# A change to a kernel

A Trainium2 kernel in raw Bass. Each change is traced through the code before it is run; then its result is given, and at the end why.

## The inputs

From the reference program:

~~~python
kernel_name = 'mk_seq_postln_d2_jaxref_r4_9a4b2d'
~~~

The reference program's inputs, by name, type and shape:

~~~text
L0_attn_x: float32 [2, 2048, 256]
L0_attn_rms1_w: float32 [256]
L0_attn_rms2_w: float32 [256]
L0_attn_in_proj_w: float32 [1024, 256]
L0_attn_conv_w: float32 [512, 4]
L0_attn_conv_b: float32 [512]
L0_attn_x_proj_w: float32 [48, 512]
L0_attn_dt_proj_w: float32 [512, 16]
L0_attn_dt_proj_b: float32 [512]
L0_attn_A_log: float32 [512, 16]
L0_attn_D_skip: float32 [512]
L0_attn_out_proj_w: float32 [256, 512]
L0_attn_fc1_w: float32 [512, 256]
L0_attn_fc1_b: float32 [512]
L0_attn_fc2_w: float32 [512, 512]
L0_attn_fc2_b: float32 [512]
L0_attn_fc3_w: float32 [256, 512]
L0_attn_fc3_b: float32 [256]
L0_ffn_Wr: float32 [256, 8]
L0_ffn_Wg: float32 [8, 256, 128]
L0_ffn_Wu: float32 [8, 256, 128]
L0_ffn_Wd: float32 [8, 128, 256]
L0_ffn_Sg: float32 [256, 256]
L0_ffn_Su: float32 [256, 256]
L0_ffn_Sd: float32 [256, 256]
L0_ffn_expert_bias: float32 [8]
L1_attn_Wq: float32 [256, 256]
L1_attn_Wk: float32 [256, 256]
L1_attn_Wv: float32 [256, 256]
L1_attn_Wo: float32 [256, 256]
L1_ffn_ln_g: float32 [256]
L1_ffn_ln_b: float32 [256]
L1_ffn_w_qkv_l: float32 [256, 1536]
L1_ffn_w_out_l: float32 [512, 256]
L1_ffn_null_q: float32 [256]
L1_ffn_rt_q: float32 [1, 256]
L1_ffn_rt_kv: float32 [1, 256]
L1_ffn_rms_g: float32 [256]
L1_ffn_w_q_h: float32 [256, 512]
L1_ffn_w_kv_h: float32 [256, 8, 128]
L1_ffn_null_kv: float32 [2, 8, 64]
L1_ffn_w_out_h: float32 [512, 256]
~~~

## The kernel

This version passes the check below. Parts that the changes do not touch are left out, as marked.

~~~python
import math
from contextlib import ExitStack
import concourse.bass as bass
from concourse import mybir
F32 = mybir.dt.float32
BF16 = mybir.dt.bfloat16
F32R = mybir.dt.float32r
I32 = mybir.dt.int32
U32 = mybir.dt.uint32
ALU = mybir.AluOpType
ACT = mybir.ActivationFunctionType
AXX = mybir.AxisListType.X
P = 128
# ... lines 14 to 18 left out
GT = 4
# ... lines 20 to 33 left out
    def chain(self, ins):
        self.then(ins)
        self.wait()
# ... lines 37 to 45 left out
    def sb(self, name, shape, dt=F32):
        return self.ctx.enter_context(self.nc.sbuf_tensor(f"{self.tag}_{name}", shape, dt))
# ... lines 48 to 84 left out
        A = Alloc(nc, ctx, "co")
# ... lines 86 to 109 left out
    st.chain(v.tensor_tensor(out=rest, in0=src, in1=dst[0:rows, :], op=ALU.subtract))
    st.then(v.tensor_copy(dst[32:32 + rows, :], rest))
    st.chain(v.tensor_copy(part, rest))
    st.chain(v.tensor_tensor(out=rest, in0=rest, in1=part, op=ALU.subtract))
# ... lines 114 to 116 left out
    st.chain(v.tensor_tensor(out=mv[:, :, 0], in0=mv[:, :, 0], in1=mv[:, :, 0], op=ALU.mult))
    st.chain(v.tensor_tensor(out=mv[:, :, 0], in0=mv[:, :, 0], in1=mv[:, :, 1], op=ALU.add))
    return v.tensor_scalar(mv[:, :, 1], mv[:, :, 0], RMS_EPS, None, ALU.add)
def mamba_phase(nc, X, K, I):
    with ExitStack() as ctx:
        A = Alloc(nc, ctx, "ma")
# ... lines 123 to 156 left out
        bank = [A.ps(f"bank{k}") for k in range(2)]
        S = {n: A.sem(n) for n in (
            "x_first", "x_rest", "w_in", "a_exp", "ln_one", "a_neg", "made", "diags", "front", "scan", "tail",
            "var1", "rstd1_done", "xs1_full", "turned1", "xT1_full", "halo", "u_proj", "u_out", "conv_done", "u_full", "dbc_done", "dbc_out",
            "bc_parts", "dt_raw", "ramp_out", "dt_abs", "ex_done", "w_done", "rest_done", "log_done",
            "dt_done", "wdt_done", "bc_ready", "b_spread", "c_spread", "decay_done", "c_copied", "drive_done", "scan_done", "read_done", "joined", "read_used",
            "gated", "mixed", "x1_full", "x1_added", "z_proj", "z_out", "var2", "rstd2_done", "xs2_full", "turned2", "xT2_full",
# ... lines 164 to 247 left out
        def _(pe):
# ... lines 249 to 347 left out
            def body(i, tail, front):
                def spread(n, rows, bank_, free, name):
# ... lines 350 to 419 left out
        def _(act):
# ... lines 421 to 427 left out
            def turned(name, gain, i):
                for hh in range(DH):
                    act.wait_ge(S["turned" + name], DH * i + hh + 1)
                    a.activation(xT[:, hh, :], bank[hh][:, :], ACT.Copy, scale=gain[:, hh:hh + 1]).then_inc(S[f"xT{name}_full"], 1)
            def projected(f):
                act.wait_ge(S["halo"], f + 1)
                for m in range(MB):
                    act.wait_ge(S["u_proj"], MB * f + m + 1)
                    a.activation(ubuf[:, m, CONV - 1:], bank[m % 2][:, :], ACT.Copy).then_inc(S["u_out"], 1)
# ... lines 437 to 458 left out
            def mixed(i, k):
                    act.wait_ge(S["mixed"], 2 * i + k + 1)
                    a.activation(xs[:, 2 * k:2 * k + 2, :], bank[k][:, :].rearrange("p (j d) -> p j d", d=D), ACT.Copy).then_inc(S["x1_full"], 1)
# ... lines 462 to 465 left out
            def rows_out(f):
                act.wait_ge(S["dbc_done"], f + 1)
                a.activation(dbc, bank[0][0:48, :], ACT.Copy).then_inc(S["dbc_out"], 1)
# ... lines 469 to 478 left out
            def body(i, tail, front):
# ... lines 480 to 485 left out
                def copies(n):
# ... lines 487 to 489 left out
                    a.activation(cs[n % 2][:, :], spread_c[:, :], ACT.Copy).then_inc(S["c_copied"], 1)
# ... lines 491 to 550 left out
        def _(dve):
# ... lines 552 to 682 left out
            for m in range(MB):
                v.tensor_scalar(diag_skip[:, m, :], K["ident"][:, :], skip[:, m:m + 1], None, ALU.mult).then_inc(S["diags"], 1)
# ... lines 685 to 702 left out
E = 8
# ... lines 704 to 706 left out
def moe_phase(nc, X, K, Wr, Wg, Wu, Wd, Sg, Su, Sd, expert_bias):
    with ExitStack() as ctx:
        A = Alloc(nc, ctx, "moe")
# ... lines 710 to 718 left out
        rank = A.sb("rank", [P, GT, E])
# ... lines 720 to 726 left out
        lg, spread = A.ps("lg"), A.ps("spread")
        sems = ("w_in", "ready", "xg_full", "turned", "xT_full", "logits", "routing", "splitting", "norming", "gap", "halves", "weights",
                "rwT_turned", "gated", "upped", "silued", "spreaded", "h_done", "out_done", "var", "rstd_done", "y_done", "tanh", "w_high", "w_split", "x_high", "x_split", "h_full", "h_high", "h_split", "h_rounded", "x_rounded", "w_rounded")
        S = {n: A.sem(n) for n in sems}
# ... lines 731 to 755 left out
        def _(pool):
# ... lines 757 to 759 left out
            def fetch(i):
                nc.gpsimd.tensor_copy(xg[:, :, :], X[:, bass.ds(i * GT, GT), :]).then_inc(S["xg_full"], 1)
# ... lines 762 to 791 left out
                        t = nc.tensor.transpose(gate[hh][:, j * P:(j + 1) * P], xg[:, j, hh * P:(hh + 1) * P], K["ident"][:, :])
# ... lines 793 to 819 left out
                            t = nc.tensor.transpose(spread[0:E, j * P:(j + 1) * P], rw[:, j, :], K["ident"][:, :])
# ... lines 821 to 853 left out
        def _(act):
            def turned(i):
                for hh in range(DH):
                    act.wait_ge(S["turned"], DH * i + hh + 1)
                    nc.scalar.activation(xT[:, hh, :], gate[hh][:, :], ACT.Copy).then_inc(S["xT_full"], 1)
# ... lines 859 to 869 left out
            def rounded(i, n):
                act.wait_ge(S["h_high"], UNITS * i + n + 1)
                nc.scalar.activation(h2[0][:, order[n], :], raw[:, n % 2, :], ACT.Copy).then_inc(S["h_rounded"], 1)
            def x_rounded(i):
                for hh in range(DH):
                    act.wait_ge(S["x_high"], DH * i + hh + 1)
                    nc.scalar.activation(x2[0][:, hh, :], xraw[:, hh, :], ACT.Copy).then_inc(S["x_rounded"], 1)
            nc.scalar.preload_act_table_set("silu_and_others")
            def weights_rounded(ks):
                for k in ks:
                    act.wait_ge(S["w_high"], k + 1)
                    nc.scalar.activation(PIECES[k][1], raw[:, k % 2, :], ACT.Copy).then_inc(S["w_rounded"], 1)
# ... lines 882 to 893 left out
        def _(dve):
            v = nc.vector
            def routing(i):
# ... lines 897 to 910 left out
                v.tensor_tensor(out=km[:, :], in0=m1[:, :], in1=m2[:, :], op=ALU.subtract).then_inc(S["gap"], 1)
# ... lines 912 to 918 left out
            def unit(i, n):
# ... lines 920 to 926 left out
                if u < E:
                    dve.wait_ge(S["spreaded"], E * i + u + 1)
                    v.tensor_tensor(out=now, in0=now, in1=spread[:, :], op=ALU.mult).then_inc(S["h_done"], 1)
# ... lines 930 to 954 left out
            def body(i, first_, last):
# ... lines 956 to 973 left out
                for b in range(2):
# ... lines 975 to 977 left out
                    v.tensor_tensor(out=y[:, 2 * b:2 * b + 2, :], in0=turn[b][:, :].rearrange("p (j d) -> p j d", d=D),
                                    in1=X[:, bass.ds(i * GT + 2 * b, 2), :], op=ALU.add).then_inc(S["y_done"], 1)
# ... lines 980 to 997 left out
HW = 512
HT = HW // P
# ... lines 1000 to 1002 left out
def banded_phase(nc, X, K, tag, W, heads, scale, shift, valid, norm=None, add=None, out=None):
# ... lines 1004 to 1014 left out
    with ExitStack() as ctx:
        A = Alloc(nc, ctx, tag)
# ... lines 1017 to 1031 left out
        nmax, sums, inv = ([A.sb(f"{n}{k}", [P, heads]) for k in range(2)] for n in ("nmax", "sums", "inv"))
# ... lines 1033 to 1038 left out
        bank = [A.ps(f"bank{k}") for k in range(8)]
        score, turned, outT = bank[0:4], bank[4:6], bank[6:8]
        S = {n: A.sem(n) for n in (
            "w_in", "made", "xs_full", "turned", "xT_full", "proj", "proj_out", "v_done", "v_out", "halo", "var", "rstd_done",
            "q_copied", "v_copied", "masked", "scored", "maxed", "exped", "inverted", "scaled", "prob_turned", "probT_full", "outT_done",
            "mixed_full", "out_done", "y_done", "x_done", "picks", "picked0", "picked1",
            "var1", "rstd1_done", "last", "kept", "stored", "started", "groups")}
# ... lines 1046 to 1058 left out
        MIX, PROJECT, ADD, WRITE = (1, 3, 4, 6) if twin else (1, 2, 2, 3)
# ... lines 1060 to 1074 left out
        def _(pool):
# ... lines 1076 to 1098 left out
            def prepare(b, cc, k, half=0):
# ... lines 1100 to 1103 left out
                if add:
                    g.tensor_copy(pick[k][:, :], add[1][:, bass.ds(c, 1)]).then_inc(S["picks"], 1)
# ... lines 1106 to 1117 left out
                g.tensor_copy(vs[k][:, :, :], V[:, bass.ds(cc, 2), :]).then_inc(S["v_copied"], 1)
            def gather(k):
                if add:
                    g.indirect_dma_start(out=picked[k][:, :], out_offset=None, in_=add[0],
                                         in_offset=bass.IndirectOffsetOnAxis(ap=pick[k][:, 0:1], axis=0)).then_inc(S[f"picked{k}"], 16)
# ... lines 1123 to 1147 left out
        def _(pe):
# ... lines 1149 to 1159 left out
            def scores(b, c, k, p, first=False):
                j = k * pairs + p
                n = b * CHUNKS + c
                pe.wait_ge(S["exped"], n * pairs + (0 if first else p - 3))
                if p == 0:
                    pe.wait_ge(S["q_copied"], n + 1)
                    pe.wait_ge(S["masked"], n + 1)
                t.matmul(score[j % 4][:, :], identb[:, :], mask[k][:, :].unsqueeze(1).to_broadcast([P, 2, KEYS]),
                         start=True, stop=False)
                for a in range(2):
                    ins = t.matmul(score[j % 4][:, a * KEYS:(a + 1) * KEYS], qs[k][:, head(p, a), :],
                                   KT[:, key_block(p, a), bass.ds(c * P, KEYS)], start=False, stop=(a == 1))
                ins.then_inc(S["scored"], 1)
# ... lines 1173 to 1185 left out
            def mixes(b, c, k, p):
                j = k * pairs + p
                n = b * CHUNKS + c
                pe.wait_ge(S["probT_full"], n * pairs + p + 1)
                if p == 0:
                    pe.wait_ge(S["y_done"], n - 1) if k else pe.wait_ge(S["y_done"], b * CHUNKS + before(c))
                    pe.wait_ge(S["v_copied"], n + 1)
                base, m = base_of(p), block_of(p, 0)
                for a in range(1 if twin else 2):
                    for kt in range(2):
                        h = p if twin else head(p, a)
                        ins = t.matmul(outT[k][base:base + rows, (m + a) * P:(m + a + (2 if twin else 1)) * P], vs[k][:, kt, h * rows:(h + 1) * rows],
                                       probT[j % 2][:, 2 * kt:2 * kt + 2, :].rearrange("p a q -> p (a q)") if twin else probT[j % 2][:, 2 * kt + a, :],
                                       start=(kt == 0), stop=(kt == 1), tile_position=(0, base))
                ins.then_inc(S["outT_done"], 1)
            before = lambda c: c - 1 if not isinstance(c, int) or c else 0
            def project(n, k):
                pe.wait_ge(S["mixed_full"], n + 1)
# ... lines 1204 to 1251 left out
        def _(act):
            a_ = nc.scalar
            act.wait_ge(S["w_in"], LOADED)
            act.wait_ge(S["made"], made_steps[0])
            def exps(n, k, p, first):
                j = k * pairs + p
                act.wait_ge(S["maxed"], n * pairs + p + 1)
# ... lines 1259 to 1262 left out
                for a in range(2):
                    h = head(p, a)
                    ins = a_.activation(prob[j % 4][:, a, :], score[j % 4][:, a * KEYS:(a + 1) * KEYS], ACT.Exp,
                                        bias=nmax[k][:, h:h + 1], accum_out=sums[k][:, h:h + 1])
                ins.then_inc(S["exped"], 1)
            def scales(n, k, p):
                act.wait_ge(S["inverted"], n * pairs + p + 1)
                for a in range(2):
                    h = head(p, a)
                    now = prob[(k * pairs + p) % 4][:, a, :]
                    ins = a_.activation(now, now, ACT.Copy, scale=inv[k][:, h:h + 1])
# ... lines 1274 to 1283 left out
            with act.Fori(0, BATCH) as b:
                with act.Fori(0, SGROUPS) as s:
# ... lines 1286 to 1288 left out
                    for hh in range(DH):
                        act.wait_ge(S["turned"], DH * i + hh + 1)
                        dst = xT[:, hh, halo:halo + GN]
                        if norm:
                            ins = a_.activation(dst, bank[hh][:, :], ACT.Identity, scale=gain[:, hh:hh + 1], bias=bias[:, hh:hh + 1])
                        else:
                            ins = a_.activation(dst, bank[hh][:, :], ACT.Copy)
                        ins.then_inc(S["xT_full"], 1)
                    for m in range(2 * KB):
                        act.wait_ge(S["proj"], 2 * KB * i + m + 1)
                        if m >= KB:
                            a_.activation(KT[:, m - KB, bass.ds(s * GN + shift, GN)], bank[2 + m % 2][:, :], ACT.Copy).then_inc(S["proj_out"], 1)
                        else:
                            a_.activation(QT[:, m, bass.ds(s * GN, GN)], bank[2 + m % 2][:, :], ACT.Copy).then_inc(S["proj_out"], 1)
                body(b, 0, True, False)
                with act.Fori(1, BODIES - 1) as c2:
# ... lines 1305 to 1309 left out
        def _(dve):
# ... lines 1311 to 1317 left out
            both = lambda p: slice(head(p, 0), head(p, 1) + 1, head(p, 1) - head(p, 0))
            def maxes(n, k, p, first=False):
# ... lines 1320 to 1324 left out
                v.tensor_reduce(nmax[k][:, hs], score[j % 4][:, :].rearrange("p (a j) -> p a j", j=KEYS), AXX, ALU.max,
                                negate=True).then_inc(S["maxed"], 1)
# ... lines 1327 to 1335 left out
            def invert(n, k, p):
                dve.wait_ge(S["exped"], n * pairs + p + 1)
                v.reciprocal(inv[k][:, both(p)], sums[k][:, both(p)]).then_inc(S["inverted"], 1)
                if not twin:
                    dve.wait_ge(S["inverted"], n * pairs + p + 1)
                    for a in range(2):
                        h = head(p, a)
                        now = prob[(k * pairs + p) % 4][:, a, :]
                        ins = v.tensor_scalar(now, now, inv[k][:, h:h + 1], None, ALU.mult)
                    ins.then_inc(S["scaled"], 1)
            def mix(n, k):
                dve.wait_ge(S["outT_done"], (n + 1) * pairs)
                blocks = outT[k][:, :].rearrange("p (m q) -> p m q", q=P)
                if not twin:
                    v.tensor_copy(mixed[:, :, :], blocks).then_inc(S["mixed_full"], 1)
                    return
                v.tensor_scalar(other[:, :, :], blocks[:, 1::2, :], keep[:, 1:2], None, ALU.mult).then_inc(S["last"], 1)
                dve.wait_ge(S["last"], n + 1)
                v.scalar_tensor_tensor(out=mixed[:, :, :], in0=blocks[:, 0::2, :], scalar=keep[:, 0:1], in1=other[:, :, :],
                                       op0=ALU.mult, op1=ALU.add).then_inc(S["mixed_full"], 1)
            ENDS = 4 if add else 3
            def adds(b, c, n, k):
                st = Steps(dve, S["started"], ENDS, n)
                xc = X[:, bass.ds(n, 1), :].rearrange("p a d -> p (a d)")
# ... lines 1360 to 1368 left out
            def writes(n):
                xc = X[:, bass.ds(n, 1), :].rearrange("p a d -> p (a d)")
                dve.wait_ge(S["rstd1_done"], n + 1)
                v.tensor_scalar(xc, y[:, :], mv1[:, 0, 0:1], rstd1[:, 0:1], ALU.subtract, ALU.mult).then_inc(S["x_done"], 1)
# ... lines 1373 to 1393 left out
            with dve.Fori(0, BATCH) as b:
                if halo:
                    v.memset(xT[:, :, 0:halo], 0.0).then_inc(S["halo"], 1)
                with dve.Fori(0, SGROUPS) as s:
# ... lines 1398 to 1400 left out
                    if norm:
                        xj = lambda j: X[:, bass.ds(i * GT + j, 1), :].rearrange("p a d -> p (a d)")
# ... lines 1403 to 1405 left out
                        for j in range(GT):
                            ins = v.tensor_scalar(xs[:, j, :], xj(j), mv[:, j, 0:1], rstd[:, j:j + 1], ALU.subtract, ALU.mult)
                    else:
                        ins = v.tensor_copy(xs[:, :, :], X[:, bass.ds(i * GT, GT), :])
                    ins.then_inc(S["xs_full"], 1)
                    for j in range(VGROUP):
                        dve.wait_ge(S["v_done"], b * VOUT + s * VGROUP + j + 1)
                        v.tensor_copy(V[:, bass.ds(s * GT + j * VB + (0 if halo else 1), VB), :],
# ... lines 1414 to 1424 left out
                with dve.Fori(1, BODIES - 1) as c2:
# ... lines 1426 to 1433 left out
        made.chain(g.affine_select(out=band[:, :], in_=band[:, :], compare_op=ALU.is_ge, fill=-BIG, base=-1,
                                   pattern=[[1, KEYS]], channel_multiplier=-1))
        made.chain(g.affine_select(out=band[:, :], in_=band[:, :], compare_op=ALU.is_ge, fill=-BIG, base=P,
                                   pattern=[[-1, KEYS]], channel_multiplier=1))
    W = {n: I["L1_attn_W" + n] for n in "qkvo"}
    banded_phase(nc, X, K, "sw", W, heads=16, scale=0.25, shift=P, valid=valid)
LH, DHD = 8, 64
NQ, NKV = 256, 512
QT_, KVT = NQ // P, NKV // P
K_EFF = [min(n * 9 / 8, SEQ) for n in (NQ, NKV)]
ITERS = 50
UNROLL = 7
DT = 8
BT = SEQ // P
PROBLEMS = 2 * BATCH
ROUTES = ((0, QT_), (1, QT_), (2, KVT), (3, KVT))
RANKED = BATCH * (QT_ + KVT)
# ... lines 1451 to 1456 stand in the diff
    with ExitStack() as ctx:
        A = Alloc(nc, ctx, "ro")
        rt = A.sb("rt", [P, 2, D])
        prod = [A.sb(f"prod{k}", [P, DT, D]) for k in range(2)]
        s, d, ex = A.sb("s", [P, PROBLEMS, T]), A.sb("d", [P, PROBLEMS, T]), A.sb("ex", [P, PROBLEMS, T])
# ... lines 1462 to 1464 left out
        ones, before = A.sb("ones", [P, P]), A.sb("before", [P, P])
        kneg = A.sb("kneg", [P, PROBLEMS, 4])
        base = A.sb("base", [P, PROBLEMS, T])
        go_on = A.sb("go_on", [P, PROBLEMS, T])
        iota, ptok = A.sb("iota", [P, NKV]), A.sb("ptok", [P, 1])
        score, key = A.sb("score", [P, PROBLEMS, T]), A.sb("key", [P, PROBLEMS, T])
        digit = A.sb("digit", [P, 4], U32)
        cand, kept, cut = A.sb("cand", [P, PROBLEMS, 4]), A.sb("kept", [P, PROBLEMS, 4]), A.sb("cut", [P, PROBLEMS])
        less = A.sb("less", [P, PROBLEMS * 4, T])
        lt, eq, sel, incl, rank = (A.sb(n, [P, PROBLEMS, T]) for n in ("lt", "eq", "sel", "incl", "rank"))
# ... lines 1475 to 1481 stand in the diff
        S = {n: A.sem(n) for n in ("loaded", "weighed", "summed_up", "spilled", "made", "dve", "maxed", "max_turned", "max_diag", "max_spread", "shifted", "exped",
                                   "summed", "totalled", "logged", "low", "scored", "counted", "tallied", "flagged", "placed", "ties",
                                   "chosen", "vals_full", "hot_full", "hot_used", "listed", "rows_full", "gathered")}
        xd = R["xd"]
        block = ctx.enter_context(nc.Block())
# ... lines 1487 to 1496 left out
        def _(pool):
# ... lines 1498 to 1504 left out
            for r in range(2):
                half = slice(r * BATCH, (r + 1) * BATCH)
                made.then(g.memset(kneg[:, half, :], -(NQ, NKV)[r] / P))
# ... lines 1508 to 1515 left out
            made.chain(g.iota(iota[:, :], pattern=[[1, NKV]], base=0, channel_multiplier=0, allow_small_or_imprecise_dtypes=True))
            made.chain(g.iota(ptok[:, :], pattern=[[0, 1]], base=0, channel_multiplier=1, allow_small_or_imprecise_dtypes=True))
            for q in range(PROBLEMS):
                made.chain(g.tensor_copy(vals[:, q, :, 3], ptok[:, :].to_broadcast([P, T])))
                made.chain(g.iota(vals[:, q, :, 4], pattern=[[P, T]], base=q % BATCH * SEQ, channel_multiplier=0,
# ... lines 1521 to 1523 left out
            for q, blocks in ROUTES:
                for blk in range(blocks):
                    n = SLOT(q, blk)
                    pool.wait_ge(S["rows_full"], PROBLEMS)
                    g.indirect_dma_start(out=R["x"][:, n, :], out_offset=None, in_=xd,
                                         in_offset=bass.IndirectOffsetOnAxis(ap=rows[:, n:n + 1], axis=0)).then_inc(S["gathered"], 16)
            pool.wait_ge(S["gathered"], 16 * RANKED)
        @block.tensor
        def _(pe):
            t = nc.tensor
            pe.wait_ge(S["made"], made_steps[0])
            pe.wait_ge(S["maxed"], 1)
            t.transpose(small[0:PROBLEMS, 0:P], part[:, :], K["ident"][:, :]).then_inc(S["max_turned"], 1)
            pe.wait_ge(S["max_diag"], 1)
            t.matmul(small[:, 0:PROBLEMS], ones[0:PROBLEMS, :], diag[:, :], start=True, stop=True).then_inc(S["max_spread"], 1)
            with pe.Fori(0, (ITERS - 1) // UNROLL) as i7:
# ... lines 1540 to 1543 left out
            with pe.Fori(0, DIGITS // UNROLL) as i7:
                for u in range(UNROLL):
                    pe.wait_ge(S["counted"], i7 * UNROLL + u + 1)
                    t.matmul(small[:, 0:4 * PROBLEMS], ones[:, :], count[:, :], start=True, stop=False)
                    t.matmul(small[:, 0:4 * PROBLEMS], ones[:, :], flat(kneg), start=False, stop=True).then_inc(S["tallied"], 1)
            pe.wait_ge(S["flagged"], 1)
            t.matmul(small[:, 0:PROBLEMS], ones[:, :], part[:, :], start=True, stop=False)
            t.matmul(small[:, 0:PROBLEMS], ones[:, :], kneg[:, :, 0], start=False, stop=True)
            for k, flags in ((1, eq), (2, sel)):
                pe.wait_ge(S["flagged"], k)
                t.matmul(tri[:, 0:PROBLEMS * T], before[:, :], flat(flags), start=True, stop=True)
                t.matmul(tot[:, 0:PROBLEMS * T], ones[:, :], flat(flags), start=True, stop=True).then_inc(S["placed"], 1)
            pe.wait_ge(S["vals_full"], 1)
            for q, blocks in ROUTES:
                for blk in range(blocks):
# ... lines 1559 to 1572 stand in the diff
                ins.then_inc(S["listed"], 1)
        @block.scalar
        def _(act):
            a_ = nc.scalar
            a_.preload_act_table_set("natural_log_exp_and_others")
            tiles = s[:, :, :].rearrange("p (r b) t -> p r (b t)", r=2)
            with act.Fori(0, TILES // DT) as i:
                act.wait_ge(S["weighed"], i + 1)
                for j in range(DT):
                    ins = a_.activation(prod[1][:, j, :], prod[1][:, j, :], ACT.Copy, accum_out=tiles[:, 1, bass.ds(i * DT + j, 1)])
                ins.then_inc(S["summed_up"], 1)
            with act.Fori(0, (ITERS - 1) // UNROLL) as i7:
                for u in range(UNROLL):
                    i = i7 * UNROLL + u
                    act.wait_ge(S["shifted"], i + 1)
                    a_.activation(ex[:, :, :], d[:, :, :], ACT.Exp).then_inc(S["exped"], 1)
                    act.wait_ge(S["totalled"], i + 1)
                    a_.activation(lnt[:, :], totals[:, 0:PROBLEMS], ACT.Ln).then_inc(S["logged"], 1)
            act.wait_ge(S["low"], 1)
            a_.activation(score[:, :, :], d[:, :, :], ACT.Exp).then_inc(S["scored"], 1)
        @block.vector
        def _(dve):
            v = nc.vector
            tt = v.tensor_tensor
            wide = lambda a: over(a[:, :], T)
# ... lines 1598 to 1600 left out
            with dve.Fori(0, TILES // DT) as i:
                st = Steps(dve, S["dve"], 2, i)
                xg = X[:, bass.ds(i * DT, DT), :]
# ... lines 1604 to 1606 left out
                st.chain(v.tensor_reduce(tiles[:, 0, bass.ds(i * DT, DT)], prod[0][:, :, :], AXX, ALU.add))
# ... lines 1608 to 1610 left out
            v.tensor_reduce(part[:, :], s[:, :, :], AXX, ALU.max).then_inc(S["maxed"], 1)
# ... lines 1612 to 1614 left out
            st.chain(v.tensor_reduce(top[:, :], small[0:PROBLEMS, 0:P], AXX, ALU.max))
            v.tensor_scalar(diag[:, :], K["ident"][0:PROBLEMS, 0:PROBLEMS], top[:, 0:1], None, ALU.mult).then_inc(S["max_diag"], 1)
            dve.wait_ge(S["max_spread"], 1)
            st.then(tt(out=s[:, :, :], in0=s[:, :, :], in1=over(small[:, 0:PROBLEMS], T), op=ALU.subtract))
            st.chain(tt(out=na[:, :], in0=first[:, :], in1=small[:, 0:PROBLEMS], op=ALU.subtract))
            start = st.base + st.n
            with dve.Fori(0, (ITERS - 1) // UNROLL) as i7:
                for u in range(UNROLL):
# ... lines 1623 to 1627 left out
                    tt(out=d[:, :, :], in0=d[:, :, :], in1=wide(m), op=ALU.subtract).then_inc(S["shifted"], 1)
                    st.then(tt(out=mk[:, :], in0=m[:, :], in1=logk[:, :], op=ALU.subtract))
# ... lines 1630 to 1637 left out
            st.chain(tt(out=s[:, :, :], in0=s[:, :, :], in1=wide(na), op=ALU.subtract))
# ... lines 1639 to 1643 left out
            with dve.Fori(0, DIGITS // UNROLL) as i7:
                for u in range(UNROLL):
# ... lines 1646 to 1650 left out
                    for c in range(4):
                        ins = tt(out=less[:, c * PROBLEMS:(c + 1) * PROBLEMS, :], in0=key[:, :, :], in1=over(cand[:, :, c], T), op=ALU.is_lt)
# ... lines 1653 to 1657 left out
                    st.chain(v.scalar_tensor_tensor(out=kept[:, :, :], in0=small[:, 0:4 * PROBLEMS].rearrange("p (q c) -> p q c", c=4),
# ... lines 1659 to 1666 left out
            def places():
                st.chain(v.tensor_tensor_scan(flat(incl), flat(go_on), tot[:, 0:PROBLEMS * T], 0.0, ALU.mult, ALU.add))
                st.chain(tt(out=flat(rank), in0=flat(incl), in1=tot[:, 0:PROBLEMS * T], op=ALU.subtract))
                st.chain(tt(out=flat(rank), in0=flat(rank), in1=tri[:, 0:PROBLEMS * T], op=ALU.add))
            dve.wait_ge(S["placed"], 1)
            places()
            st.chain(tt(out=rank[:, :, :], in0=rank[:, :, :], in1=over(small[:, 0:PROBLEMS], T), op=ALU.add))
            st.chain(v.scalar_tensor_tensor(out=sel[:, :, :], in0=rank[:, :, :], scalar=0.0, in1=eq[:, :, :], op0=ALU.is_lt, op1=ALU.mult))
# ... lines 1675 to 1678 left out
            for k in range(3):
                ins = v.tensor_copy(vals[:, :, :, k], d[:, :, :])
                if k < 2:
                    st.chain(ins)
                    st.chain(tt(out=d[:, :, :], in0=d[:, :, :], in1=vals[:, :, :, k], op=ALU.subtract))
# ... lines 1684 to 1686 left out
            places()
            nq = slice(0, BATCH)
            st.chain(tt(out=incl[:, nq, :], in0=rank[:, nq, :], in1=base[:, nq, :], op=ALU.add))
            st.chain(tt(out=incl[:, nq, :], in0=incl[:, nq, :], in1=sel[:, nq, :], op=ALU.mult))
            st.then(v.tensor_scalar(R["pick"][:, :], incl[:, nq, :].rearrange("p b t -> p (b t)"), float(BATCH * NQ), None, ALU.add))
# ... lines 1692 to 1703 stand in the diff
                for blk in range(blocks):
                    n = SLOT(q, blk)
                    st.then(v.tensor_reduce(R["score"][:, n:n + 1], acc[blk][:, 8 * q:8 * q + 3], AXX, ALU.add))
                    with nc.allow_low_precision(reason="whole numbers"):
                        ins = v.tensor_reduce(rows[:, n:n + 1], acc[blk][:, 8 * q + 3:8 * q + 5], AXX, ALU.add)
                ins.then_inc(S["rows_full"], 1)
def heavy_block(nc, X, K, I, R):
    w = lambda n: I["L1_ffn_" + n]
    RT = QT_ + KVT
    with ExitStack() as ctx:
        A = Alloc(nc, ctx, "he")
        wq, wk, wv = (A.sb(n, [P, DH, HW]) for n in ("wq", "wk", "wv"))
        wo, gain = A.sb("wo", [P, HT, D]), A.sb("gain", [P, DH])
        nkey, nval = A.sb("nkey", [P, HT, 2]), A.sb("nval", [LH, HW])
        expand = A.sb("expand", [LH, HT, P])
# ... lines 1719 to 1721 left out
        qT, kvT = A.sb("qT", [P, DH, NQ]), A.sb("kvT", [P, DH, NKV])
        Q, KK, V = A.sb("Q", [P, HT, NQ]), A.sb("K", [P, HT, NKV]), A.sb("V", [P, KVT, HW])
        prob = [A.sb(f"prob{k}", [P, NKV]) for k in range(3)]
        probT = [A.sb(f"probT{k}", [P, KVT, P]) for k in range(2)]
        nsim, nmax, sums, nprob, inv = (A.sb(n, [P, LH]) for n in ("nsim", "nmax", "sums", "nprob", "inv"))
        nprobT, invT = A.sb("nprobT", [LH, P]), A.sb("invT", [LH, P])
        invs, mixed = A.sb("invs", [P, HT, P]), A.sb("mixed", [P, HT, P])
        y = [A.sb(f"y{k}", [P, D]) for k in range(QT_)]
        bank = [A.ps(f"bank{k}") for k in range(8)]
        score, turned, outT, nullT, small = bank[0:3], bank[3:5], bank[5], bank[6], bank[7]
# ... lines 1732 to 1738 stand in the diff
        heads_of = lambda a: a[:, :, :].rearrange("p h (e c) -> p h e c", c=DHD)
        loads = [(wq[:, :, :], w("w_q_h").rearrange("(h p) e -> p h e", p=P))]
        loads += [(heads_of(wk)[:, hh], w_kv[:, hh, :, 0:DHD]) for hh in range(DH)]
        loads += [(heads_of(wv)[:, hh], w_kv[:, hh, :, DHD:]) for hh in range(DH)]
        loads += [(wo[:, :, :], w("w_out_h").rearrange("(h p) e -> p h e", p=P)),
                  (gain[:, :], w("rms_g").rearrange("(h p) -> p h", p=P))]
        loads += [(nkey[DHD * a:DHD * (a + 1), :, a], w("null_kv")[0].rearrange("(m a) d -> a d m", a=2)[a]) for a in range(2)]
        loads += [(nval[h:h + 1, h * DHD:(h + 1) * DHD], w("null_kv")[1, h:h + 1, :]) for h in range(LH)]
# ... lines 1747 to 1749 left out
        def _(sp):
# ... lines 1751 to 1755 left out
            with sp.Fori(0, BATCH) as b:
                for k in range(QT_):
                    sp.wait_ge(S["y_full"], b * QT_ + k + 1)
                    sp.dma_start(R["out"][bass.ds(b * NQ + k * P, P), :], y[k][:, :]).then_inc(S["stored"], 16)
            sp.wait_ge(S["stored"], 16 * BATCH * QT_)
        @block.gpsimd
        def _(pool):
            g = nc.gpsimd
            g.memset(nkey[:, :, :], 0.0).then_inc(S["zeroed"], 1)
            g.memset(nval[:, :], 0.0).then_inc(S["zeroed"], 1)
# ... lines 1766 to 1774 left out
            with pool.Fori(0, BATCH) as b:
# ... lines 1776 to 1778 left out
        def _(pe):
# ... lines 1780 to 1782 left out
            with pe.Fori(0, BATCH) as b:
                pe.wait_ge(S["xs_full"], b + 1)
                for hh in range(DH):
                    for j in range(QT_):
                        t.transpose(bank[2][:, hh * NQ + j * P:hh * NQ + (j + 1) * P], xs[:, j, hh * P:(hh + 1) * P], K["ident"][:, :])
                    for j in range(KVT):
                        ins = t.transpose(bank[hh][:, j * P:(j + 1) * P], xs[:, QT_ + j, hh * P:(hh + 1) * P], K["ident"][:, :])
                    ins.then_inc(S["turned"], 1)
                pe.wait_ge(S["xT_full"], 2 * DH * (b + 1))
                for m in range(HT):
# ... lines 1793 to 1797 left out
                for m in range(HT):
                    if m >= 2:
                        pe.wait_ge(S["k_out"], HT * b + m - 1)
# ... lines 1801 to 1806 left out
                    for hh in range(DH):
                        ins = t.matmul(bank[j % 2][:, :], kvT[:, hh, j * P:(j + 1) * P], wv[:, hh, :], start=(hh == 0), stop=(hh == DH - 1))
                    ins.then_inc(S["v_done"], 1)
                pe.wait_ge(S["q_out"], QT_ * (b + 1))
                pe.wait_ge(S["k_out"], HT * (b + 1))
                pe.wait_ge(S["v_out"], KVT * (b + 1))
# ... lines 1813 to 1819 stand in the diff
                        t.matmul(score[h % 3][:, :], Q[base:base + DHD, m, tokens], KK[base:base + DHD, m, :], start=True, stop=True,
                                 tile_position=(base, 0)).then_inc(S["scored"], 1)
                    def turns(h):
                        pe.wait_ge(S["exped"], c * LH + h + 1)
                        if h >= 2:
                            pe.wait_ge(S["probT_full"], c * LH + h - 1)
                        for kt in range(KVT):
                            ins = t.transpose(turned[h % 2][:, kt * P:(kt + 1) * P], prob[h % 3][:, kt * P:(kt + 1) * P], K["ident"][:, :])
                        ins.then_inc(S["prob_turned"], 1)
                    def mixes(h):
                        pe.wait_ge(S["probT_full"], c * LH + h + 1)
                        m, base = h // 2, h % 2 * DHD
                        for kt in range(KVT):
# ... lines 1833 to 1865 stand in the diff
                    ins.then_inc(S["out_done"], 1)
        @block.scalar
        def _(act):
            a_ = nc.scalar
            act.wait_ge(S["w_in"], LOADED)
            with act.Fori(0, BATCH) as b:
                for hh in range(DH):
                    act.wait_ge(S["turned"], DH * b + hh + 1)
                    a_.activation(kvT[:, hh, :], bank[hh][:, :], ACT.Copy, scale=gain[:, hh:hh + 1]).then_inc(S["xT_full"], 1)
                for hh in range(DH):
                    a_.activation(qT[:, hh, :], bank[2][:, hh * NQ:(hh + 1) * NQ], ACT.Copy, scale=gain[:, hh:hh + 1]).then_inc(S["xT_full"], 1)
                for n in range(2):
                    act.wait_ge(S["q_done"], 2 * b + n + 1)
                    a_.activation(Q[:, 2 * n:2 * n + 2, :], bank[3 + n][:, :].rearrange("p (m q) -> p m q", m=2), ACT.Copy,
                                  scale=DHD ** -0.5).then_inc(S["q_out"], 1)
                for m in range(HT):
                    act.wait_ge(S["k_done"], HT * b + m + 1)
                    a_.activation(KK[:, m, :], bank[5 + m % 2][:, :], ACT.Copy).then_inc(S["k_out"], 1)
                for k in range(QT_):
                    c = b * QT_ + k
                    for h in range(LH):
                        act.wait_ge(S["maxed"], c * LH + h + 1)
                        if h >= 3:
                            act.wait_ge(S["prob_turned"], c * LH + h - 2)
                        a_.activation(prob[h % 3][:, :], score[h % 3][:, :], ACT.Exp, bias=nmax[:, h:h + 1],
# ... lines 1891 to 1900 stand in the diff
        def _(dve):
            v = nc.vector
            with dve.Fori(0, BATCH) as b:
                st = Steps(dve, S["dve"], 2 * RT + 3 + QT_ * (LH + 2), b)
                row = lambda j: R["x"][:, bass.ds(b * RT + j, 1), :].rearrange("p a d -> p (a d)")
# ... lines 1906 to 1913 left out
                for j in range(KVT):
                    dve.wait_ge(S["v_done"], KVT * b + j + 1)
                    v.tensor_scalar(V[:, j, :], bank[j % 2][:, :], R["score"][:, bass.ds(b * RT + QT_ + j, 1)], None,
                                    ALU.mult).then_inc(S["v_out"], 1)
                for k in range(QT_):
                    c = b * QT_ + k
                    dve.wait_ge(S["null_scored"], c + 1)
                    v.tensor_scalar(nsim[:, :], small[:, 0:LH], -1.0, None, ALU.mult).then_inc(S["null_out"], 1)
                    def maxes(h):
                        dve.wait_ge(S["scored"], c * LH + h + 1)
                        st.chain(v.tensor_reduce(nmax[:, h:h + 1], score[h % 3][:, :], AXX, ALU.max, negate=True))
                        if h == 0:
                            dve.wait_ge(S["null_out"], c + 1)
                        v.tensor_tensor(out=nmax[:, h:h + 1], in0=nmax[:, h:h + 1], in1=nsim[:, h:h + 1], op=ALU.min).then_inc(S["maxed"], 1)
                    maxes(0)
                    maxes(1)
# ... lines 1930 to 1944 stand in the diff
                    st.chain(v.tensor_tensor(out=mixed[:, :, :], in0=both(outT), in1=invs[:, :, :], op=ALU.mult))
                    dve.wait_ge(S["null_mixed"], c + 1)
                    v.tensor_tensor(out=invs[:, :, :], in0=both(nullT), in1=invs[:, :, :], op=ALU.mult).then_inc(S["invs_used"], 1)
                    dve.wait_ge(S["invs_used"], c + 1)
                    v.tensor_tensor(out=mixed[:, :, :], in0=mixed[:, :, :], in1=invs[:, :, :], op=ALU.add).then_inc(S["mixed_full"], 1)
                    dve.wait_ge(S["stored"], 16 * QT_ * b)
                    dve.wait_ge(S["out_done"], c + 1)
                    v.tensor_scalar(y[k][:, :], small[:, 0:D], R["score"][:, bass.ds(b * RT + k, 1)], None, ALU.mult).then_inc(S["y_full"], 1)
                st.close()
def routed_phase(nc, X, K, I, out):
# ... lines 1955 to 1959 left out
    with ExitStack() as ctx:
        R = {"xd": nc.dram_tensor("x_rows", (TOK, D), F32).ap(), "out": nc.dram_tensor("heavy_rows", (BATCH * NQ + 1, D), F32).ap(),
             "pick": ctx.enter_context(nc.sbuf_tensor("pick", [P, TILES], U32))}
        with ExitStack() as inner:
            R["x"] = inner.enter_context(nc.sbuf_tensor("routed_x", [P, RANKED, D], F32))
            R["score"] = inner.enter_context(nc.sbuf_tensor("routed_score", [P, RANKED], F32))
# ... lines 1966 to 1969 left out
        banded_phase(nc, X, K, "li", W, heads=LH, scale=DHD ** -0.5, shift=P // 2, valid=valid, norm=(w("ln_g"), w("ln_b")),
                     add=(R["out"], R["pick"]), out=out)
def lay_out(inputs, np):
    a = {k: np.asarray(v) for k, v in inputs.items()}
    for name in ("L0_attn_in_proj_w", "L0_attn_x_proj_w", "L0_attn_dt_proj_w", "L0_attn_out_proj_w", "L0_attn_fc1_w",
                 "L0_attn_fc2_w", "L0_attn_fc3_w", "L1_attn_Wq", "L1_attn_Wk", "L1_attn_Wv", "L1_attn_Wo"):
        a[name] = a[name].T
    a["L0_attn_x_proj_w"] = np.concatenate([a["L0_attn_x_proj_w"][:, RANK:], a["L0_attn_x_proj_w"][:, :RANK]], axis=1)
    return a
def program(nc, A, out):
    with ExitStack() as ctx:
        X = ctx.enter_context(nc.sbuf_tensor("X", [P, TILES, D], F32))
        K = {"ident": ctx.enter_context(nc.sbuf_tensor("ident", [P, P], F32)),
# ... lines 1983 to 2003 left out
~~~

## The check

Each version is built for the chip and then run in the instruction-level simulator with its race detector on. The run must end, and the outputs must be finite and agree with the reference within bounds. A version can fail by a data race, a semaphore race, a deadlock, NaN or inf, wrong values, a read of memory that it has not written, or a refusal by the build. The simulator fills memory that was never written with NaN and refuses most reads of bytes that still belong to an earlier tile.

## Change 1, to the kernel above

~~~diff
--- before.py
+++ after.py
@@ -1451,6 +1451,7 @@
 SLOT = lambda q, blk: q % BATCH * (QT_ + KVT) + (QT_ if q >= BATCH else 0) + blk
 KEY_SCALE, KEY_LOW = 2.0 ** -38, 2.0 ** -63
 KEY_HIGH = 2.0 ** -31 * (1 - 2.0 ** -24)
+HOT, ROWS = 4, 8
 DIGITS = 14
 def route_block(nc, X, K, I, R):
     T = BT
@@ -1475,7 +1476,7 @@
         count = A.sb("count", [P, PROBLEMS * 4])
         vals = A.sb("vals", [P, PROBLEMS, T, 5], BF16)
         zeros = A.sb("zeros", [P, P], BF16)
-        hot = [A.sb(f"hot{k}", [P, NKV], BF16) for k in range(2)]
+        hot = [A.sb(f"hot{k}", [P, NKV], BF16) for k in range(HOT)]
         rows = A.sb("rows", [P, RANKED], U32)
         small, totals, tri, tot = (A.ps(n) for n in ("small", "totals", "tri", "tot"))
         acc = [A.ps(f"acc{k}") for k in range(KVT)]
@@ -1559,14 +1560,14 @@
                     t.matmul(acc[blk][:, 8 * q:8 * q + 5], zeros[:, :], vals[:, q, 0, :], start=True, stop=False)
                 if q == 0:
                     ins = t.matmul(acc[KVT - 1][:, 0:5], zeros[:, :], vals[:, 0, 0, :], start=True, stop=True)
-                    ins.then_inc(S["hot_used"], 1)
-                with pe.Fori(0, T // 4) as t4:
-                    for t_ in range(4):
-                        k = t_ % 2
-                        pe.wait_ge(S["hot_full"], q * T + t4 * 4 + t_ + 1)
+                    ins.then_inc(S["hot_used"], HOT)
+                with pe.Fori(0, T // ROWS) as t8:
+                    for t_ in range(ROWS):
+                        k = t_ % HOT
+                        pe.wait_ge(S["hot_full"], q * T + t8 * ROWS + t_ + 1)
                         for blk in range(blocks):
                             ins = t.matmul(acc[blk][:, 8 * q:8 * q + 5], hot[k][:, blk * P:(blk + 1) * P],
-                                           vals[:, q, bass.ds(t4 * 4 + t_, 1), :].rearrange("p a c -> p (a c)"), start=False, stop=False)
+                                           vals[:, q, bass.ds(t8 * ROWS + t_, 1), :].rearrange("p a c -> p (a c)"), start=False, stop=False)
                         ins.then_inc(S["hot_used"], 1)
                 for blk in range(blocks):
                     ins = t.matmul(acc[blk][:, 8 * q:8 * q + 5], zeros[:, :], vals[:, q, 0, :], start=False, stop=True)
@@ -1692,12 +1693,12 @@
             st.chain(v.scalar_tensor_tensor(out=rank[:, :, :], in0=rank[:, :, :], scalar=1.0, in1=sel[:, :, :], op0=ALU.add, op1=ALU.mult))
             st.chain(v.tensor_scalar(rank[:, :, :], rank[:, :, :], -1.0, None, ALU.add))
             for q, blocks in ROUTES:
-                with dve.Fori(0, T // 4) as t4:
-                    for t_ in range(4):
-                        k = t_ % 2
-                        n = q * T + t4 * 4 + t_
-                        dve.wait_ge(S["hot_used"], n)
-                        v.tensor_scalar(hot[k][:, 0:blocks * P], iota[:, 0:blocks * P], rank[:, q, bass.ds(t4 * 4 + t_, 1)], None,
+                with dve.Fori(0, T // ROWS) as t8:
+                    for t_ in range(ROWS):
+                        k = t_ % HOT
+                        n = q * T + t8 * ROWS + t_
+                        dve.wait_ge(S["hot_used"], n + 1)
+                        v.tensor_scalar(hot[k][:, 0:blocks * P], iota[:, 0:blocks * P], rank[:, q, bass.ds(t8 * ROWS + t_, 1)], None,
                                         ALU.is_equal).then_inc(S["hot_full"], 1)
             dve.wait_ge(S["listed"], PROBLEMS)
             for q, blocks in ROUTES:
@@ -1732,7 +1733,7 @@
         S = {n: A.sem(n) for n in (
             "w_in", "zeroed", "made", "dve", "var", "rstd_done", "xs_full", "turned", "xT_full", "q_done", "q_out", "k_done", "k_out", "v_done",
             "v_out", "null_scored", "null_out", "scored", "maxed", "exped", "prob_turned", "probT_full", "outT_done", "null_shift",
-            "null_exped", "inv_done", "nprob_turned", "nprobT_full", "inv_turned", "invT_full", "null_mixed", "invs_used", "spread", "invs_full",
+            "null_exped", "inv_done", "nprobT_full", "inv_turned", "invT_full", "null_mixed", "invs_used", "spread", "invs_full",
             "mixed_full", "out_done", "y_full", "stored")}
         block = ctx.enter_context(nc.Block())
         w_kv = w("w_kv_h").rearrange("(h p) e c -> p h e c", p=P)
@@ -1813,7 +1814,8 @@
                 for k in range(QT_):
                     c = b * QT_ + k
                     tokens = slice(k * P, (k + 1) * P)
-                    def scores(h):
+                    def scores(h, ahead=0):
+                        tokens = slice((k + ahead) * P, (k + ahead + 1) * P)
                         if h >= 3:
                             pe.wait_ge(S["exped"], c * LH + h - 2)
                         m, base = h // 2, h % 2 * DHD
@@ -1833,33 +1835,36 @@
                             ins = t.matmul(outT[base:base + DHD, m * P:(m + 1) * P], V[:, kt, h * DHD:(h + 1) * DHD], probT[h % 2][:, kt, :],
                                            start=(kt == 0), stop=(kt == KVT - 1), tile_position=(0, base))
                         ins.then_inc(S["outT_done"], 1)
-                    if k:
-                        pe.wait_ge(S["mixed_full"], c)
+                    if k == 0:
+                        scores(0)
+                        scores(1)
+                    else:
                         pe.wait_ge(S["y_full"], c)
                     for m in range(HT):
                         ins = t.matmul(small[:, 2 * m:2 * m + 2], Q[:, m, tokens], nkey[:, m, :], start=True, stop=True)
                     ins.then_inc(S["null_scored"], 1)
-                    scores(0)
-                    scores(1)
                     for h in range(LH):
                         if h + 2 < LH:
                             scores(h + 2)
                         turns(h)
                         if h >= 1:
                             mixes(h - 1)
+                    pe.wait_ge(S["null_exped"], c + 1)
+                    t.transpose(small[0:LH, 0:P], nprob[:, :], K["ident"][:, :])
+                    pe.wait_ge(S["inv_done"], c + 1)
+                    t.transpose(small[0:LH, P:2 * P], inv[:, :], K["ident"][:, :]).then_inc(S["inv_turned"], 1)
                     mixes(LH - 1)
-                    pe.wait_ge(S["null_exped"], c + 1)
-                    t.transpose(small[0:LH, 0:P], nprob[:, :], K["ident"][:, :]).then_inc(S["nprob_turned"], 1)
                     pe.wait_ge(S["nprobT_full"], c + 1)
-                    for m in range(HT):
-                        ins = t.matmul(nullT[:, m * P:(m + 1) * P], nval[:, m * P:(m + 1) * P], nprobT[:, :], start=True, stop=True)
-                    ins.then_inc(S["null_mixed"], 1)
-                    pe.wait_ge(S["inv_done"], c + 1)
-                    t.transpose(small[0:LH, 0:P], inv[:, :], K["ident"][:, :]).then_inc(S["inv_turned"], 1)
                     pe.wait_ge(S["invT_full"], c + 1)
                     for m in range(HT):
                         ins = t.matmul(small[:, m * P:(m + 1) * P], expand[:, m, :], invT[:, :], start=True, stop=True)
                     ins.then_inc(S["spread"], 1)
+                    for m in range(HT):
+                        ins = t.matmul(nullT[:, m * P:(m + 1) * P], nval[:, m * P:(m + 1) * P], nprobT[:, :], start=True, stop=True)
+                    ins.then_inc(S["null_mixed"], 1)
+                    if k + 1 < QT_:
+                        scores(0, 1)
+                        scores(1, 1)
                     pe.wait_ge(S["mixed_full"], c + 1)
                     for m in range(HT):
                         ins = t.matmul(small[:, 0:D], mixed[:, m, :], wo[:, m, :], start=(m == 0), stop=(m == HT - 1))
@@ -1891,10 +1896,9 @@
                                       accum_out=sums[:, h:h + 1]).then_inc(S["exped"], 1)
                     act.wait_ge(S["null_shift"], c + 1)
                     a_.activation(nprob[:, :], nprob[:, :], ACT.Exp).then_inc(S["null_exped"], 1)
-                    act.wait_ge(S["nprob_turned"], c + 1)
+                    act.wait_ge(S["inv_turned"], c + 1)
                     a_.activation(nprobT[:, :], small[0:LH, 0:P], ACT.Copy).then_inc(S["nprobT_full"], 1)
-                    act.wait_ge(S["inv_turned"], c + 1)
-                    a_.activation(invT[:, :], small[0:LH, 0:P], ACT.Copy).then_inc(S["invT_full"], 1)
+                    a_.activation(invT[:, :], small[0:LH, P:2 * P], ACT.Copy).then_inc(S["invT_full"], 1)
                     act.wait_ge(S["spread"], c + 1)
                     a_.activation(invs[:, :, :], small[:, :].rearrange("p (m q) -> p m q", q=P), ACT.Copy).then_inc(S["invs_full"], 1)
         @block.vector
@@ -1930,15 +1934,17 @@
                     for h in range(LH):
                         if h + 2 < LH:
                             maxes(h + 2)
+                        if h == LH - 2:
+                            dve.wait_ge(S["maxed"], (c + 1) * LH)
+                            v.tensor_tensor(out=nprob[:, :], in0=nmax[:, :], in1=nsim[:, :], op=ALU.subtract).then_inc(S["null_shift"], 1)
+                        if h == LH - 1:
+                            dve.wait_ge(S["null_exped"], c + 1)
+                            st.chain(v.tensor_tensor(out=sums[:, :], in0=sums[:, :], in1=nprob[:, :], op=ALU.add))
+                            v.reciprocal(inv[:, :], sums[:, :]).then_inc(S["inv_done"], 1)
                         dve.wait_ge(S["prob_turned"], c * LH + h + 1)
                         if h >= 2:
                             dve.wait_ge(S["outT_done"], c * LH + h - 1)
                         v.tensor_copy(probT[h % 2][:, :, :], turned[h % 2][:, :].rearrange("p (n q) -> p n q", q=P)).then_inc(S["probT_full"], 1)
-                    dve.wait_ge(S["maxed"], (c + 1) * LH)
-                    v.tensor_tensor(out=nprob[:, :], in0=nmax[:, :], in1=nsim[:, :], op=ALU.subtract).then_inc(S["null_shift"], 1)
-                    dve.wait_ge(S["null_exped"], c + 1)
-                    st.chain(v.tensor_tensor(out=sums[:, :], in0=sums[:, :], in1=nprob[:, :], op=ALU.add))
-                    v.reciprocal(inv[:, :], sums[:, :]).then_inc(S["inv_done"], 1)
                     dve.wait_ge(S["outT_done"], (c + 1) * LH)
                     dve.wait_ge(S["invs_full"], c + 1)
                     both = lambda a: a[:, :].rearrange("p (m q) -> p m q", q=P)
~~~

### Trace

1. The diff, in order.
 - Constants `HOT, ROWS = 4, 8`.
 - `hot` grows from 2 to 4 bf16 tiles [P, 512].
 - PE routing: the first `hot_used` increment becomes `HOT`, and the loop takes 8 tiles per trip.
 - DVE routing: slot `t_ % HOT`, waits for `n + 1`, 8 tiles per trip.
 - `nprob_turned` is dropped.
 - PE `scores` gains `ahead`, which shifts the `Q` columns. It touches banks 0 and 1.
 - PE chunk body: the `mixed_full` wait at its head goes. The `nprob` and `inv` transposes move before the last `mixes`, into bank 7 columns 0:128 and 128:256. The spread now precedes `nullT` (bank 6), then come scores ahead.
 - ACT: one `inv_turned` wait, two copies.
 - DVE: the `nprob` subtract moves to h == 6, and the sum and reciprocal to h == 7.

2. Does the ring count protect a slot? After PE's first matmul and m uses, `hot_used` is 4 + m. Writing tile n needs use n-4 finished, so m = n-3 and the value is n+1. The code waits `n + 1`.
 - Tiles 0 to 3 wait for 1 to 4, all met by the first increment.
 - Tile 4 waits for 5, meaning tile 0 was used.
 - At the end of a trip, tile 7 waits for 8, meaning use of tile 3, the same slot.
 
 All increments come from PE in order, so no other increment can meet these waits.

3. Can DVE's new wait at tile 0 hang? It needs PE past `vals_full`. The old code already needed value 1 at n = 1, before any later DVE work, so PE reached that increment with DVE stalled at tile 1. The only thing extra held back is tile 0, and PE's initial matmuls read `zeros` and `vals`, not `hot`. Closed by those operands.

4. Do trips of 8 cover T? `SEQ` is left out. The printed `with act.Fori(1, BODIES - 1)` and the old trips of 4 suggest a T of 8 or 16, not proven. With T = 16, t8 = 1 and t_ = 7 give column 15, `hot_full` wait q*16+16, slot 3. T is a multiple of 4, so slots continue across q. Growth is 2 x 1024 = 2048 bytes per partition. The total is not fully printed.

5. Is an increment of 4 on a matmul allowed? The Trainium skill's overview lists compute semaphores as stepping by 1, stated as a constraint without a described enforcement. `then_inc` takes a count. Numerically nothing breaks, since waits are `wait_ge`. This remains an open build risk.

6. Heavy block, chunk k = 0. `scores(0)` and `scores(1)` write banks 0 and 1 after the waits for `q_out`, `k_out` and `v_out`. V's readers of banks 0 and 1 are thus finished, and Q and K are written. The null matmuls write bank 7 at the same place relative to the batch waits as before. Only the PE order of writes to independent banks has changed.

7. Scores ahead at the end of k = 0. Heads map to banks 0,1,2,0,1,2,0,1, so bank 0 was last read for h = 6 and bank 1 for h = 7. PE's `turns(7)` waits `exped >= c*8+8`, and ACT's exp followed DVE's max by `maxed`. Both readers are finished. `Q` columns are 128:256, the tokens of k = 1. `scored` then reads c*8+10, exactly what DVE expects for the next c. At k = 1 no ahead scores are issued, as `if k + 1 < QT_` is false; the next batch starts its own. `scores(2)` in the next chunk uses bank 2, last read for h = 5, also covered.

8. Is the removed `mixed_full` wait missed? It protected `outT`, `nullT` and `small`. PE already waits `mixed_full >= c+1` before the output projection of the preceding chunk, which is the same value. `y_full` remains before the null matmuls of k = 1.

9. Deadlock around the moved DVE work, c = 0.
 - DVE h = 5 issues max 7. At h = 6 it waits `maxed` 8 and writes `nprob`, giving `null_shift` 1. It then waits `prob_turned` 7 and `outT_done` 5, and copies.
 - PE's `turns(6)` and `mixes(4)` need only `exped` 7 and `probT_full` 5, so both come.
 - ACT's exp 7 needs `maxed` 8 and `prob_turned` 5. Then it has `null_shift` and gives `null_exped`.
 - DVE h = 7 takes it, writes `inv`, then waits `prob_turned` 8. PE's `turns(7)` needs `exped` 8 and `probT_full` 6, so it arrives.
 - PE then does `mixes(6)` (`probT_full` 7, from h = 6), the transposes (`null_exped`, `inv_done`) and `mixes(7)` (`probT_full` 8).
 
 No wait points backward; the chain runs through.

10. Bank 7 within a chunk. The null scores are read into `nsim`; DVE waits `null_out` before `maxed`, so `null_exped` implies the read is over before PE's transpose. Can ACT read columns 0:128 while PE writes 128:256 of the same bank? ACT's wait is `inv_turned`, attached to the second transpose. The Trainium skill's TensorE page says matmuls complete in program order, so the first transpose has landed too. The second may clear written bits but not data, and nothing accumulates there. PE waits `nprobT_full` and `invT_full` before the spread overwrites the bank. ACT then reads all 512 columns after `spread`; PE's next write of bank 7 waits `mixed_full`, behind DVE's `invs_full` wait.

11. Banks 5 and 6. DVE reads `outT` after `outT_done` 8. `nullT` is written now after `spread`, while ACT reads bank 7; different banks. DVE reads it after `null_mixed`. PE reads `nprobT` there; ACT's next write of `nprobT` waits `inv_turned` for c+1, later in PE order. `invT` is likewise safe.

12. SBUF operands. The `sums` add follows `null_exped`, behind all eight exps on ACT. The next chunk's exps come after ACT's `inv_turned` wait, which implies `inv_done`, so the reciprocal's read of `sums` is over. `nprob` is next rewritten after DVE passed `null_mixed`, later than both transposes. The subtract's operands `nmax` and `nsim` are covered by the `maxed` and `null_out` waits.

13. Step count: DVE chains 8 maxes, 1 sum and 1 product per chunk, LH + 2 = 10, unchanged. `nprob_turned` loses both its printed increment and its printed wait.

14. No failure was found. The riskiest new access is the ahead score write to bank 1 while head 7 has barely finished; `pe.wait_ge(S["exped"], c * LH + h + 1)` in `turns(7)` closes it. What is left is the increment of 4 and the unprinted `SEQ`. The forecast is a pass.

Verdict before the run: it passes the check (chance of passing: 88 in 100).

### Result

The version passed the check.

## Why change 1 passed

A near version failed with a data race:

~~~text
PsumBankConflict: PSUM bank conflict (core 0): Activation READ(he_bank7) and the earlier PE WRITE(he_bank7) both use PSUM bank 7, partitions 0-31, and nothing orders them: the earlier instruction is PE instruction #6620 and engine Activation is only synchronized with PE instructions through #6619.
Prior Instruction I-9456 :  PE Matmult wait:S[he_inv_done]>=R[PE_tmp_9451] out=[dt.float32@he_bank7_set+128:[[512, 8], [1, 128]]] in=[dt.float32@ident_set:[[128, 128], [1, 128]], dt.float32@he_inv_set:[[8, 128], [1, 8]]] start_tensor_calc=True stop_tensor_calc=True is_transpose=True tile_size=(128, 32) tile_position=(0, 0)  update:S[he_inv_turned]++1
[cut]
~~~

From that version to this one:

~~~diff
--- before.py
+++ after.py
@@ -1734,5 +1734,5 @@
             "w_in", "zeroed", "made", "dve", "var", "rstd_done", "xs_full", "turned", "xT_full", "q_done", "q_out", "k_done", "k_out", "v_done",
             "v_out", "null_scored", "null_out", "scored", "maxed", "exped", "prob_turned", "probT_full", "outT_done", "null_shift",
-            "null_exped", "inv_done", "nprob_turned", "nprobT_full", "inv_turned", "invT_full", "null_mixed", "invs_used", "spread", "invs_full",
+            "null_exped", "inv_done", "nprobT_full", "inv_turned", "invT_full", "null_mixed", "invs_used", "spread", "invs_full",
             "mixed_full", "out_done", "y_full", "stored")}
         block = ctx.enter_context(nc.Block())
@@ -1851,5 +1851,5 @@
                             mixes(h - 1)
                     pe.wait_ge(S["null_exped"], c + 1)
-                    t.transpose(small[0:LH, 0:P], nprob[:, :], K["ident"][:, :]).then_inc(S["nprob_turned"], 1)
+                    t.transpose(small[0:LH, 0:P], nprob[:, :], K["ident"][:, :])
                     pe.wait_ge(S["inv_done"], c + 1)
                     t.transpose(small[0:LH, P:2 * P], inv[:, :], K["ident"][:, :]).then_inc(S["inv_turned"], 1)
@@ -1897,7 +1897,6 @@
                     act.wait_ge(S["null_shift"], c + 1)
                     a_.activation(nprob[:, :], nprob[:, :], ACT.Exp).then_inc(S["null_exped"], 1)
-                    act.wait_ge(S["nprob_turned"], c + 1)
+                    act.wait_ge(S["inv_turned"], c + 1)
                     a_.activation(nprobT[:, :], small[0:LH, 0:P], ACT.Copy).then_inc(S["nprobT_full"], 1)
-                    act.wait_ge(S["inv_turned"], c + 1)
                     a_.activation(invT[:, :], small[0:LH, P:2 * P], ACT.Copy).then_inc(S["invT_full"], 1)
                     act.wait_ge(S["spread"], c + 1)
~~~

The place most easily broken is PSUM bank 7 at the end of a chunk. PE writes the `nprob` transpose to `small[0:LH, 0:P]` and the `inv` transpose to `small[0:LH, P:2 * P]`, and ACT copies both out. The columns differ, but both transposes use one bank and partitions 0-31.

In the near version ACT waited for `nprob_turned` and copied columns 0:128 at once. The second transpose, PE #6620, could still be writing. The message names that write with its wait on `he_inv_done`, and says ACT was synchronized only through #6619, likely the first transpose.

This version puts `act.wait_ge(S["inv_turned"], c + 1)` before both copies. That increment sits on the second transpose, and the Trainium skill's TensorE page says matmuls start and complete in program order, so both writes are over. Before PE overwrites the bank with the spread it waits for `nprobT_full` and `invT_full`.

The deciding rule comes from the message and the skill's PSUM page: two engines on one bank and quadrant must be ordered, disjoint columns or not.

The early scores are covered as well. `turns(7)` waits for all eight exps, and each exp follows its max, so banks 0 and 1 are free. The hot ring's wait for `n + 1` means use n-4 is finished.

The trace in hindsight. Step 10 decided it: it asked whether ACT can read columns 0:128 while PE writes 128:256 of the same bank, and closed it with `inv_turned` on the second transpose. Recounted: tile 4 waits for 5; at `h == 6` the waits are `maxed` 8, `prob_turned` 7 and `outT_done` 5; the chained steps are 8 + 1 + 1 = 10.

Step 14 ranked the bank 1 score write as riskiest; the near run points at bank 7 instead. Step 4 rested on the left-out `SEQ` and a guess of T as 8 or 16; step 2 alone does not settle the trip count. The pass settles, for the build and simulator, the increment of `HOT`, the trips of 8 and the added 2048 bytes per partition. A chip run of this version is not run.

To carry over. When two PE writes to disjoint columns of one PSUM bank and quadrant are placed back to back, with no PE wait for the first read between them, check that the first read by another engine waits for the later write, not just for the one whose data it takes.
